# A change to a kernel

A Trainium2 kernel in raw Bass for eight cores. Each change is traced through the code before it is run; then its result is given, and at the end why.

## The inputs

From the reference program:

~~~python
kernel_name = 'mk_seq_preln_d1_jaxref_1024_80472a'
def setup_inputs(seed: int = 0):
    np.random.seed(seed)
    _w = jnp.asarray
    def _L0_attn_setup():
        import jax, jax.numpy as jnp
        import numpy as np
        B, S, D, H, DH, FF = (4, 4096, 1024, 16, 64, 4096)
        EPS = 1e-06
        def _layer_norm(x, g, b):
            m = jnp.mean(x, axis=-1, keepdims=True)
            v = jnp.mean(jnp.square(x - m), axis=-1, keepdims=True)
            return (x - m) * jax.lax.rsqrt(v + 1e-05) * g + b
        key = jax.random.key(seed)
        ks = jax.random.split(key, 8)
        s = 0.02
        return {'src': jax.random.normal(ks[0], (B, S, D), dtype=jnp.float32), 'Wq': jax.random.normal(ks[1], (D, H * DH), dtype=jnp.float32) * s, 'bq': jnp.zeros((H * DH,), jnp.float32), 'Wk': jax.random.normal(ks[2], (D, H * DH), dtype=jnp.float32) * s, 'bk': jnp.zeros((H * DH,), jnp.float32), 'Wv': jax.random.normal(ks[3], (D, H * DH), dtype=jnp.float32) * s, 'bv': jnp.zeros((H * DH,), jnp.float32), 'Wo': jax.random.normal(ks[4], (H * DH, D), dtype=jnp.float32) * s, 'bo': jnp.zeros((D,), jnp.float32), 'W1': jax.random.normal(ks[5], (D, FF), dtype=jnp.float32) * s, 'b1': jnp.zeros((FF,), jnp.float32), 'W2': jax.random.normal(ks[6], (FF, D), dtype=jnp.float32) * s, 'b2': jnp.zeros((D,), jnp.float32), 'g1': jnp.ones((D,), jnp.float32), 'be1': jnp.zeros((D,), jnp.float32), 'g2': jnp.ones((D,), jnp.float32), 'be2': jnp.zeros((D,), jnp.float32)}
    _L0_attn_in = _L0_attn_setup()
    def _L0_ffn_setup():
        import jax, jax.numpy as jnp
        import numpy as np
        R = 64
        key = jax.random.key(seed)
        k1, k2, k3 = jax.random.split(key, 3)
        B, S, D_IN, D_OUT = (8, 4096, 1024, 1024)
        x = jax.random.normal(k1, (B, S, D_IN), dtype=jnp.float32)
        weight = jax.random.normal(k2, (D_OUT, D_IN), dtype=jnp.float32) * (1.0 / np.sqrt(D_IN))
        disha = jax.random.normal(k3, (R, D_OUT), dtype=jnp.float32) * 0.01
        return {'x': x, 'weight': weight, 'disha': disha}
    _L0_ffn_in = _L0_ffn_setup()
    _d = {
        "L0_attn_src": _L0_attn_in["src"],
        "L0_attn_Wq": _L0_attn_in["Wq"],
        "L0_attn_bq": _L0_attn_in["bq"],
        "L0_attn_Wk": _L0_attn_in["Wk"],
        "L0_attn_bk": _L0_attn_in["bk"],
        "L0_attn_Wv": _L0_attn_in["Wv"],
        "L0_attn_bv": _L0_attn_in["bv"],
        "L0_attn_Wo": _L0_attn_in["Wo"],
        "L0_attn_bo": _L0_attn_in["bo"],
        "L0_attn_W1": _L0_attn_in["W1"],
        "L0_attn_b1": _L0_attn_in["b1"],
        "L0_attn_W2": _L0_attn_in["W2"],
        "L0_attn_b2": _L0_attn_in["b2"],
        "L0_attn_g1": _L0_attn_in["g1"],
        "L0_attn_be1": _L0_attn_in["be1"],
        "L0_attn_g2": _L0_attn_in["g2"],
        "L0_attn_be2": _L0_attn_in["be2"],
        "L0_ffn_weight": _L0_ffn_in["weight"],
        "L0_ffn_disha": _L0_ffn_in["disha"],
    }
    _x0 = _d["L0_attn_src"]
    _d["L0_attn_src"] = jax.random.normal(jax.random.fold_in(jax.random.key(seed), 1), (8, 4096, 1024), dtype=_x0.dtype)
    del _x0
    return _d
~~~

## The kernel

This version passes the check below. Parts that the changes do not touch are left out, as marked.

~~~python
import contextlib
import numpy as np
import ml_dtypes
import concourse.bass as bass
import concourse.mybir as mybir
from concourse.bass_utils import run_bass_kernel_spmd
F32 = mybir.dt.float32
BF16 = mybir.dt.bfloat16
U8 = mybir.dt.uint8
AF = mybir.ActivationFunctionType
ALU = mybir.AluOpType
S, D, P, T, H, DH, FF = 4096, 1024, 128, 32, 16, 64, 4096
NCH = D // P
NFCH = FF // P
NSUP = T // 2
NG = T // 4
HALF = 512
EPS_LN = 1e-5
EPS_Z = 1e-6
BF = np.dtype(ml_dtypes.bfloat16)
def build_nc():
    nc = bass.Bass("TRN2", target_bir_lowering=False, dynamic_dma_scratch_size=2048)
    x_d = nc.dram_tensor("x", [S, D], F32, kind="ExternalInput").ap()
    wq_d = nc.dram_tensor("Wq", [D, D], F32, kind="ExternalInput").ap()
    wk_d = nc.dram_tensor("Wk", [D, D], F32, kind="ExternalInput").ap()
    wv_d = nc.dram_tensor("Wv", [D, D], F32, kind="ExternalInput").ap()
    wo_d = nc.dram_tensor("Wo", [D, D], F32, kind="ExternalInput").ap()
    w1_d = nc.dram_tensor("W1", [D, FF], F32, kind="ExternalInput").ap()
    w2_d = nc.dram_tensor("W2", [FF, D], F32, kind="ExternalInput").ap()
    wf_d = nc.dram_tensor("WfT", [D, D], F32, kind="ExternalInput").ap()
    dsh_d = nc.dram_tensor("disha2", [P, D], F32, kind="ExternalInput").ap()
    bqc_d = nc.dram_tensor("bqc", [P, NCH], F32, kind="ExternalInput").ap()
    bvc_d = nc.dram_tensor("bvc", [P, NCH], F32, kind="ExternalInput").ap()
    b1_d = nc.dram_tensor("b1c", [P, NFCH], F32, kind="ExternalInput").ap()
    bkb_d = nc.dram_tensor("bkr", [P, D], F32, kind="ExternalInput").ap()
    bob_d = nc.dram_tensor("bor", [P, D], F32, kind="ExternalInput").ap()
    b2b_d = nc.dram_tensor("b2r", [P, D], F32, kind="ExternalInput").ap()
    g1_d = nc.dram_tensor("g1r", [P, D], F32, kind="ExternalInput").ap()
    be1_d = nc.dram_tensor("be1r", [P, D], F32, kind="ExternalInput").ap()
    g2_d = nc.dram_tensor("g2r", [P, D], F32, kind="ExternalInput").ap()
    be2_d = nc.dram_tensor("be2r", [P, D], F32, kind="ExternalInput").ap()
    idb_d = nc.dram_tensor("identb", [P, P], BF16, kind="ExternalInput").ap()
    one_d = nc.dram_tensor("onesb", [P, P], BF16, kind="ExternalInput").ap()
    out_d = nc.dram_tensor("out", [S, D], F32, kind="ExternalOutput").ap()
    qt_d = nc.dram_tensor("qt_s", [NSUP, P, 2, NCH, P], BF16, kind="Internal").ap()
    xb_d = nc.dram_tensor("xb_s", [T, P, D], F32, kind="Internal").ap()
    ARENA = 227072
    es = contextlib.ExitStack()
    with es:
        arena = es.enter_context(nc.sbuf_tensor("arena", [P, ARENA], U8))
        av = arena.ap()
        def VF(off, n):
            return av[:, off:off + 4 * n].bitcast(F32)
        def VB(off, n):
            return av[:, off:off + 2 * n].bitcast(BF16)
        def chunks(v):
            return v.rearrange("p (c s) -> p c s", c=NCH)
        w2_v = [VB(2048 * c, D) for c in range(NFCH)]
        REG = [65536 + 16384 * r for r in range(6)]
# ... lines 60 to 62 left out
        wk_v = chunks(VB(REG[1], NCH * D))
        wv_v = chunks(VB(REG[4], NCH * D))
        wq_v = chunks(VB(REG[5], NCH * D))
        wo_v = chunks(VB(REG[2], NCH * D))
        W = 163840
        srcT = [chunks(VB(REG[3], NCH * 512)), chunks(VB(REG[3] + 8192, NCH * 512)),
                chunks(VB(W + 53248, NCH * 512))]
        xbuf = [VF(W, D), VF(W + 4096, D)]
        zf = VF(W + 8192, D)
        kacc = VF(W + 12288, D)
        xbst = VF(W + 16384, D)
        be2b = VF(W + 20480, D)
        kbf = [VB(W + 24576, D), VB(W + 26624, D)]
        vbf = [VB(W + 28672, D), VB(W + 30720, D)]
        srcbf = [VB(W + 32768, D), VB(W + 34816, D)]
        kahi, kalo = srcbf
        qst = [VB(W + 36864 + 4096 * h, 2 * D).rearrange("p (u c s) -> p u c s", u=4, c=4)
               for h in range(2)]
        zq = [VB(2048 * 31, 512), VB(2048 * 31 + 1024, 512)]
        bk1b = VF(W + 45056, D)
        eq = [VB(W + 49152, 512), VB(W + 50176, 512)]
        ebf = VB(W + 51200, D)
        slot = [VF(W + 4096 * k, D) for k in range(6)]
        g1b, be1b = VF(W + 24576, D), VF(W + 28672, D)
        bob = VB(W + 57344, D)
        nb = VB(W + 34816, D)
        g2b = VF(W + 36864, D)
        dsh2 = g2b
        x1T = [chunks(VB(W + 45056, NCH * 256)), chunks(VB(W + 40960, NCH * 256))]
# ... lines 92 to 99 left out
        onesb = VB(o + 256, P)
        b1c = VF(o + 512, NFCH)
        mrc = VF(o + 640, 2 * T).rearrange("p (k t) -> p k t", k=2)
        m0c, r0c = VF(o + 640, T), VF(o + 768, T)
        nm0c = VF(o + 896, T)
        bqc, bq1c = VF(o + 1024, NCH), VF(o + 1056, NCH)
        bvc, kscol = VF(o + 1088, NCH), VF(o + 1120, NCH)
        bnst = [VF(o + 1152 + 48 * k, 12).rearrange("p (k n) -> p k n", k=2) for k in range(6)]
# ... lines 108 to 117 left out
        psY = es.enter_context(nc.psum_tensor("psY", [P, 2048], F32))
        psH = es.enter_context(nc.psum_tensor("psH", [P, 1024], F32))
        psS = es.enter_context(nc.psum_tensor("psS", [P, 1024], F32))
        psK, psV = psY[:, 0:1024], psY[:, 1024:2048]
# ... lines 122 to 124 left out
        sbf = [psS.ap().bitcast(BF16)[:, 1024 * k:1024 * (k + 1)] for k in range(2)]
        psT = sbf[1]
        ps_ks = sbank[1][:, 0:NCH]
        def sema(name):
            return es.enter_context(nc.semaphore(name))
        s_id, s_const, s_rows = sema("id_in"), sema("const_in"), sema("rows_in")
        s_wk, s_wv, s_wq, s_wo = sema("wk_in"), sema("wv_in"), sema("wq_in"), sema("wo_in")
        s_w2, s_w1 = sema("w2_in"), [sema("w1_in%d" % j) for j in range(4)]
        s_x = [sema("x_in0"), sema("x_in1")]
        s_xbst = sema("xb_out")
        s_qst, s_q = [sema("qt_out0"), sema("qt_out1")], sema("qt_in")
        s_q1, s_g1, s_g2, s_bo, s_b2 = (sema("qt1_in"), sema("g1_in"), sema("g2_in"),
                                        sema("bo_in"), sema("b2_in"))
        s_xs, s_xb = [sema("xs_in0"), sema("xs_in1")], sema("xb_in")
        s_wf, s_dsh = [sema("wf_in0"), sema("wf_in1")], sema("dsh_in")
        s_out = [sema("out0"), sema("out1")]
        a_mem, a_bn, a_var, a_ln, a_rstd = (sema("a_mem"), sema("a_bn"), sema("a_var"),
                                            sema("a_ln"), sema("a_rstd"))
        a_src, a_tr, a_ev, a_k, a_v, a_z = (sema("a_src"), sema("a_tr"), sema("a_ev"),
                                            sema("a_k"), sema("a_v"), sema("a_z"))
        a_ke, a_kb, a_vb, a_kv, a_ks, a_xb = (sema("a_ke"), sema("a_kb"), sema("a_vb"),
                                              sema("a_kv"), sema("a_ks"), sema("a_xb"))
# ... lines 147 to 166 left out
        def home(j, sub):
            return slot[2 * (j % 3) + sub]
        def side(j):
            return slot[2 * ((j + 2) % 3) + 1]
        def ring(j, k):
            return slot[2 * (j % 3) + 1][:, HALF * (k % 2):HALF * (k % 2 + 1)]
        def qbuf(j):
            return qs1 if j == 1 else qs
        q_last = [sbank[0], ybank[2], sbank[0], ybank[3]]
        def q_bank(n):
            return sbank[0] if n < NCH * (NG - 2) else q_last[n % 4]
        def sync_a(sy):
            sy.dma_start(identb[:, :], idb_d).then_inc(s_id, 16)
            for t in range(T):
                if t >= 2:
                    sy.wait_ge(a_xb, t - 1)
                    sy.dma_start(xb_d[t - 2], xbst[:, :]).then_inc(s_xbst, 16)
                    sy.wait_ge(a_src, t - 1)
                sy.dma_start(xbuf[t % 2][:, :], x_d[t * P:(t + 1) * P, :]).then_inc(s_x[t % 2], 16)
                if t == 1:
                    for dst, src in [(bqc, bqc_d), (bk1b, bkb_d)]:
                        sy.dma_start(dst[:, :], src).then_inc(s_const, 16)
                    for dst, src in [(be2b, be2_d), (onesb, one_d), (b1c, b1_d), (bvc, bvc_d)]:
                        sy.dma_start(dst[:, :], src).then_inc(s_rows, 16)
            for t in (T - 2, T - 1):
                sy.wait_ge(a_xb, t + 1)
                sy.dma_start(xb_d[t], xbst[:, :]).then_inc(s_xbst, 16)
        def pool_a(gp):
            def x_be2(t):
                gp.wait_ge(s_x[t % 2], 16 * (t // 2 + 1))
                if t >= 1:
                    gp.wait_ge(s_xbst, 16 * t)
                else:
                    gp.wait_ge(s_rows, 64)
                gp.tensor_tensor(xbst[:, :], xbuf[t % 2][:, :], be2b[:, :], ALU.add).then_inc(a_xb, 1)
            def k_sum(t):
                gp.wait_ge(a_kb, t + 1)
                if t == 0:
                    gp.tensor_copy(kacc[:, :], kbf[0][:, :]).then_inc(a_ks, 1)
                else:
                    gp.wait_ge(a_ks, t)
                    gp.tensor_tensor(kacc[:, :], kacc[:, :], kbf[t % 2][:, :],
                                     ALU.add).then_inc(a_ks, 1)
            for w in range(NCH):
                gp.dma_start(wk_v[:, w, :], wk_d[w * P:(w + 1) * P, :]).then_inc(s_wk, 16)
            for w in range(NCH):
                gp.dma_start(wv_v[:, w, :], wv_d[w * P:(w + 1) * P, :]).then_inc(s_wv, 16)
            for w in range(NCH):
                gp.dma_start(wq_v[:, w, :], wq_d[w * P:(w + 1) * P, :]).then_inc(s_wq, 16)
            x_be2(0)
            x_be2(1)
            for t in range(T):
                if t + 2 < T:
                    x_be2(t + 2)
                k_sum(t)
                if t < NFCH - 1:
                    gp.dma_start(w2_v[t][:, :], w2_d[t * P:(t + 1) * P, :]).then_inc(s_w2, 16)
                if t < NCH:
                    gp.dma_start(wo_v[:, t, :], wo_d[t * P:(t + 1) * P, :]).then_inc(s_wo, 16)
                elif t < 2 * NCH:
                    w = t - NCH
                    gp.dma_start(w1_v[0][:, w, :],
                                 w1_d[w * P:(w + 1) * P, 0:D]).then_inc(s_w1[0], 16)
        def q_exp(sc, n):
            c = n % NCH
            sc.wait_ge(a_q, n + 1)
            if n >= 2:
                sc.wait_ge(a_qt, n - 1)
            sc.activation(eq[n % 2][:, :], q_bank(n), AF.Exp, bias=bqc[:, c:c + 1])
            sc.activation(zq[n % 2][:, :], q_bank(n), AF.Identity,
                          bias=bq1c[:, c:c + 1]).then_inc(a_qe, 1)
        def q_store(eng, g, h):
            eng.wait_ge(a_qt, NCH * g + 4 * (h + 1))
            for u in range(2):
                eng.dma_start(qt_d[2 * g + u][:, :, 4 * h:4 * h + 4, :],
                              qst[h][:, 2 * u:2 * u + 2, :, :]).then_inc(s_qst[h], 16)
        def act_a(sc):
            def rstd(t):
                sc.wait_ge(a_var, t + 1)
                sc.activation(r0c[:, t:t + 1], r0c[:, t:t + 1], AF.Ln, bias=EPS_LN).then_inc(a_ln, 1)
                sc.wait_ge(a_ln, t + 1)
                sc.activation(r0c[:, t:t + 1], r0c[:, t:t + 1], AF.Exp,
                              scale=-0.5).then_inc(a_rstd, 1)
            def k_exp(t):
                sc.wait_ge(a_z, t + 1)
                if t >= 1:
                    sc.wait_ge(a_kb, t)
                sc.activation(ebf[:, :], zf[:, :], AF.Exp, bias=-1.0).then_inc(a_ke, 1)
            def v_out(t):
                sc.wait_ge(a_v, t + 1)
                if t >= 2:
                    sc.wait_ge(a_kv, t - 1)
                sc.activation(vbf[t % 2][:, :], psV, AF.Copy).then_inc(a_vb, 1)
            def evac(t):
                g, lo = t // 4, (t % 4) * P
                sc.wait_ge(a_tr, t + 1)
                if g >= 3:
                    sc.wait_ge(a_q, NCH * (g - 2))
                sc.activation(srcT[g % 3][:, :, lo:lo + P], chunks(psT), AF.Copy).then_inc(a_ev, 1)
            sc.wait_ge(a_mem, 3)
            rstd(0)
            rstd(1)
            evac(0)
            for t in range(T):
                if t + 1 < T:
                    evac(t + 1)
                if t + 2 < T:
                    rstd(t + 2)
                if 7 <= t < T - 4 and t % 4 == 3:
                    q_store(sc, t // 4 - 1, 0)
                if t >= 9 and t % 4 == 1:
                    q_store(sc, t // 4 - 2, 1)
                if t == 4:
                    sc.wait_ge(a_mem, 6)
                k_exp(t)
                if 4 <= t < T - 4:
                    q_exp(sc, 2 * (t - 4))
                v_out(t)
                if 4 <= t < T - 4:
                    q_exp(sc, 2 * (t - 4) + 1)
        def q_out(v, n):
            g, c = n // NCH, n % NCH
            v.wait_ge(a_qe, n + 1)
            if c % 4 == 0 and g >= 1:
                v.wait_ge(s_qst[c // 4], 32 * g)
            v.scalar_tensor_tensor(qst[c // 4][:, :, c % 4, :],
                                   eq[n % 2][:, :].rearrange("p (u s) -> p u s", u=4), 1.0,
                                   zq[n % 2][:, :].rearrange("p (u s) -> p u s", u=4),
                                   ALU.min, ALU.max).then_inc(a_qt, 1)
        def dve_a(v):
            def stats(t):
                p = t % 2
                v.wait_ge(s_x[p], 16 * (t // 2 + 1))
                if t >= 2:
                    v.wait_ge(a_var, t - 1)
                v.bn_stats(bnst[p][:, 0, :], xbuf[p][:, 0:512])
                v.bn_stats(bnst[p][:, 1, :], xbuf[p][:, 512:1024]).then_inc(a_bn, 1)
                v.wait_ge(a_bn, t + 1)
                v.bn_aggr(mrc[:, :, t], bnst[p][:, :, :]).then_inc(a_var, 1)
            def norm(t):
                if t >= 2:
                    v.wait_ge(a_tr, t - 1)
                v.wait_ge(a_rstd, t + 1)
                v.tensor_scalar(srcbf[t % 2][:, :], xbuf[t % 2][:, :], m0c[:, t:t + 1],
                                r0c[:, t:t + 1], ALU.subtract, ALU.mult).then_inc(a_src, 1)
            def k_in(t):
                v.wait_ge(a_k, t + 1)
                if t >= 1:
                    v.wait_ge(a_kb, t)
                else:
                    v.wait_ge(a_mem, 6)
                v.tensor_tensor(zf[:, :], psK, bk1b[:, :], ALU.add).then_inc(a_z, 1)
            def k_out(t):
                v.wait_ge(a_ke, t + 1)
                if t >= 2:
                    v.wait_ge(a_kv, t - 1)
                    v.wait_ge(a_ks, t - 1)
                v.scalar_tensor_tensor(kbf[t % 2][:, :], ebf[:, :], 1.0, zf[:, :], ALU.min,
                                       ALU.max).then_inc(a_kb, 1)
            v.memset(ec[:, 0:1], EPS_LN).then_inc(a_mem, 1)
            v.memset(km1[:, 0:1], -1.0).then_inc(a_mem, 1)
            v.memset(kez[:, 0:1], EPS_Z).then_inc(a_mem, 1)
            v.memset(mhc[:, 0:1], -0.5).then_inc(a_mem, 1)
            stats(0)
            stats(1)
            norm(0)
            norm(1)
            v.wait_ge(s_const, 32)
            v.tensor_scalar(bk1b[:, :], bk1b[:, :], 1.0, None, ALU.add).then_inc(a_mem, 1)
            v.tensor_scalar(bq1c[:, :], bqc[:, :], 1.0, None, ALU.add).then_inc(a_mem, 1)
            stats(2)
            for t in range(T):
                if t + 2 < T:
                    norm(t + 2)
                k_in(t)
                k_out(t)
                if 4 <= t < T - 4:
                    q_out(v, 2 * (t - 4))
                if t + 3 < T:
                    stats(t + 3)
                if 4 <= t < T - 4:
                    q_out(v, 2 * (t - 4) + 1)
        def q_proj(te, n):
            g, c = n // NCH, n % NCH
            if n < NCH * (NG - 2):
                if n >= 1:
                    te.wait_ge(a_qe, n)
            elif n % 2 == 0:
                te.wait_ge(a_qe, n - 1 if n > NCH * (NG - 2) else n)
            elif n < NCH * (NG - 2) + 4:
                te.wait_ge(a_vb, T)
            else:
                te.wait_ge(a_qe, n - 3)
            for w in range(NCH):
                ii = te.matmul(q_bank(n), wq_v[:, w, c * P:(c + 1) * P], srcT[g % 3][:, w, :],
                               start=(w == 0), stop=(w == NCH - 1))
            ii.then_inc(a_q, 1)
        def kv_sum(te, t):
            te.wait_ge(a_kb, t + 1)
            te.wait_ge(a_vb, t + 1)
            for c in range(NCH):
                ii = te.matmul(psH[:, c * P:(c + 1) * P], vbf[t % 2][:, c * P:(c + 1) * P],
                               kbf[t % 2][:, c * P:(c + 1) * P],
                               start=(t == 0 and c in (0, 4)), stop=(t == T - 1 and c in (3, 7)))
            ii.then_inc(a_kv, 1)
        def pe_a(te):
            def src_tr(t):
                te.wait_ge(a_src, t + 1)
                if t >= 1:
                    te.wait_ge(a_ev, t)
                else:
                    te.wait_ge(s_id, 16)
                for c in range(NCH):
                    ii = te.transpose(psT[:, c * P:(c + 1) * P],
                                      srcbf[t % 2][:, c * P:(c + 1) * P], identb[:, :])
                ii.then_inc(a_tr, 1)
            def proj(t, ps, wgt, done):
                lo = (t % 4) * P
                for w in range(NCH):
                    for nh in range(2):
                        ii = te.matmul(ps[:, nh * 512:(nh + 1) * 512],
                                       srcT[(t // 4) % 3][:, w, lo:lo + P],
                                       wgt[:, w, nh * 512:(nh + 1) * 512],
                                       start=(w == 0), stop=(w == NCH - 1))
                ii.then_inc(done, 1)
            src_tr(0)
            for t in range(T):
                if t + 1 < T:
                    src_tr(t + 1)
                te.wait_ge(a_ev, t + 1)
                if t == 0:
                    te.wait_ge(s_wk, 16 * NCH)
                else:
                    te.wait_ge(a_z, t)
                proj(t, psK, wk_v, a_k)
                if t == 4:
                    te.wait_ge(s_wq, 16 * NCH)
                if 4 <= t < T - 4:
                    q_proj(te, 2 * (t - 4))
                if t == 0:
                    te.wait_ge(s_wv, 16 * NCH)
                else:
                    te.wait_ge(a_vb, t)
                proj(t, psV, wv_v, a_v)
                if 4 <= t < T - 4:
                    q_proj(te, 2 * (t - 4) + 1)
                if t >= 1:
                    kv_sum(te, t - 1)
        def x_in(sy, j, sub):
            sy.dma_start(home(j, sub)[:, :], x_d[(2 * j + sub) * P:(2 * j + sub + 1) * P, :]
                         ).then_inc(s_xs[sub], 16)
        def src_norm(sc, j, sub):
            t = 2 * j + sub
            sc.wait_ge(s_xs[sub], 16 * (j + 1))
            sc.activation(home(j, sub)[:, :], home(j, sub)[:, :], AF.Identity,
                          bias=nm0c[:, t:t + 1], scale=r0c[:, t:t + 1]).then_inc(b_src, 1)
        def bo_add(gp, j, sub):
            gp.wait_ge(b_src, 2 * j + sub + 1)
            gp.tensor_tensor(home(j, sub)[:, :], home(j, sub)[:, :], bob[:, :],
                             ALU.add).then_inc(b_bo, 1)
        def attn(te, j, sub, nh, bank):
            for c in range(NCH):
                ii = te.matmul(bank, qbuf(j)[:, sub, c, :],
                               m_v[:, c, nh * HALF:(nh + 1) * HALF], start=(c == 0),
                               stop=(c == NCH - 1))
            ii.then_inc(b_at, 1)
        def t_add(v, j, sub, nh, bank):
            half = home(j, sub)[:, nh * HALF:(nh + 1) * HALF]
            v.wait_ge(b_at, 4 * j + 2 * sub + nh + 1)
            v.wait_ge(b_bo, 2 * j + sub + 1)
            v.tensor_tensor(half, bank, half, ALU.add).then_inc(b_t, 1)
        def t_stats(v, j, sub):
            n = 2 * j + sub + 1
            v.wait_ge(b_t, 2 * n)
            v.bn_stats(bnst[sub][:, 0, :], home(j, sub)[:, 0:512])
            v.bn_stats(bnst[sub][:, 1, :], home(j, sub)[:, 512:1024]).then_inc(b_bnt, 1)
            v.wait_ge(b_bnt, n)
            v.bn_aggr(mvt[sub][:, :], bnst[sub][:, :, :]).then_inc(b_mvt, 1)
        def t_rstd(gp, j, sub):
            gp.wait_ge(b_mvt, 2 * j + sub + 1)
            gp.tensor_scalar(rt[sub][:, :], mvt[sub][:, 1:2], EPS_LN, None,
                             ALU.add).then_inc(b_et, 1)
            gp.wait_ge(b_et, 2 * j + sub + 1)
            gp.tensor_tensor(rt[sub][:, :], rt[sub][:, :], mhc[:, :], ALU.pow).then_inc(b_rt, 1)
        def x1(v, j, sub):
# ... lines 452 to 457 left out
            v.scalar_tensor_tensor(hm[:, :], hm[:, :], rt[sub][:, 0:1], be1b[:, :], ALU.mult,
                                   ALU.add).then_inc(b_x1, 1)
        def x1_cast(sc, j, sub):
            sc.wait_ge(b_x1, 2 * j + sub + 1)
# ... lines 462 to 465 left out
            elif j == 1:
                sc.wait_ge(b_tx, 2)
            sc.activation(nb[:, :], home(j, sub)[:, :], AF.Copy).then_inc(b_x1b, 1)
        def b2_add(gp, j, sub):
            gp.wait_ge(b_x1b, 2 * j + sub + 1)
            gp.tensor_tensor(home(j, sub)[:, :], home(j, sub)[:, :], b2b[:, :],
                             ALU.add).then_inc(b_b2, 1)
        def x1_tr(te, j, sub, bank):
            te.wait_ge(b_x1b, 2 * j + sub + 1)
            for c in range(NCH):
                ii = te.transpose(bank[:, c * P:(c + 1) * P], nb[:, c * P:(c + 1) * P],
                                  identb[:, :])
            ii.then_inc(b_tx, 1)
        def x1_out(sc, j, sub, bank):
            sc.wait_ge(b_tx, 2 * j + sub + 1)
            if j >= 2:
# ... lines 482 to 485 left out
            sc.activation(x1T[j % 2][:, :, sub * P:(sub + 1) * P], chunks(bank),
                          AF.Copy).then_inc(b_xT, 1)
        def q_in(sy, j):
            sy.dma_start(qs[:, :, :, :], qt_d[j]).then_inc(s_q, 16)
        def den(te, j, k, bank, done):
            for c in (2 * k, 2 * k + 1):
                lo = 256 * (c % 2)
                ii = te.matmul(bank[:, lo:lo + 256].rearrange("p (u s) -> p u s", u=2),
                               ksb[:, c, :], qbuf(j)[:, :, c, :], start=(c % 2 == 0),
                               stop=(c % 2 == 1))
            ii.then_inc(done, 1)
        def den_out(sc, j, k, bank):
            sc.wait_ge(b_den, 4 * (j - 2) + k + 1)
            if k >= 2:
                sc.wait_ge(b_qh, 4 * (j - 2) + k - 1)
            elif j >= 3:
                sc.wait_ge(s_out[1], 16 * (j - 2))
            sc.activation(ring(j, k), bank, AF.Identity, bias=EPS_Z).then_inc(b_de, 1)
        def q_hat(v, j, k, z, done):
            pair = qbuf(j)[:, :, 2 * k:2 * k + 2, :].rearrange("p u c s -> p c u s")
            v.tensor_tensor(pair, pair, z.rearrange("p (c u s) -> p c u s", c=2, u=2),
                            ALU.mult).then_inc(done, 1)
        def q_scale(v, j, k):
            n = 4 * (j - 2) + k + 1
            v.wait_ge(b_de, n)
            v.reciprocal(ring(j, k), ring(j, k)).then_inc(b_rc, 1)
            v.wait_ge(b_rc, n)
            q_hat(v, j, k, ring(j, k), b_qh)
        def xb_in(sy, j, sub):
            sy.dma_start(side(j)[:, :], xb_d[2 * j + sub]).then_inc(s_xb, 16)
        def u_add(v, j, k):
            half = home(j, k // 2)[:, (k % 2) * HALF:(k % 2 + 1) * HALF]
            v.wait_ge(b_yd, 4 * j + k + 1)
            v.wait_ge(b_b2, 2 * j + k // 2 + 1)
            v.tensor_tensor(half, ybank[k], half, ALU.add).then_inc(b_u, 1)
        def u_stats(v, j, sub):
            n = 2 * j + sub + 1
            v.wait_ge(b_u, 2 * n)
            v.bn_stats(bnst[2 + sub][:, 0, :], home(j, sub)[:, 0:512])
            v.bn_stats(bnst[2 + sub][:, 1, :], home(j, sub)[:, 512:1024]).then_inc(b_bnu, 1)
            v.wait_ge(b_bnu, n)
            v.bn_aggr(mvu[sub][:, :], bnst[2 + sub][:, :, :]).then_inc(b_mvu, 1)
        def u_rstd(gp, j, sub):
            gp.wait_ge(b_mvu, 2 * j + sub + 1)
            gp.tensor_scalar(ru[sub][:, :], mvu[sub][:, 1:2], EPS_LN, None,
                             ALU.add).then_inc(b_eu, 1)
            gp.wait_ge(b_eu, 2 * j + sub + 1)
            gp.tensor_tensor(ru[sub][:, :], ru[sub][:, :], mhc[:, :], ALU.pow).then_inc(b_ru, 1)
# ... lines 534 to 540 left out
        def xa(v, j, sub):
# ... lines 542 to 545 left out
            v.scalar_tensor_tensor(hm[:, :], hm[:, :], ru[sub][:, 0:1], side(j)[:, :], ALU.mult,
                                   ALU.add).then_inc(b_xa, 1)
            v.wait_ge(b_xa, n)
            v.bn_stats(bnst[4 + sub][:, 0, :], hm[:, 0:512])
            v.bn_stats(bnst[4 + sub][:, 1, :], hm[:, 512:1024]).then_inc(b_bnx, 1)
            v.wait_ge(b_bnx, n)
            v.bn_aggr(mvx[sub][:, :], bnst[4 + sub][:, :, :]).then_inc(b_mvx, 1)
        def x_rstd(gp, j, sub):
            gp.wait_ge(b_mvx, 2 * j + sub + 1)
            gp.tensor_scalar(rx[sub][:, :], mvx[sub][:, 1:2], EPS_LN, None,
                             ALU.add).then_inc(b_ex, 1)
            gp.wait_ge(b_ex, 2 * j + sub + 1)
            gp.tensor_tensor(rx[sub][:, :], rx[sub][:, :], mhc[:, :], ALU.pow).then_inc(b_rx, 1)
        def n_norm(v, j, sub):
            n = 2 * j + sub + 1
            v.wait_ge(b_rx, n)
            if sub == 0:
                v.wait_ge(b_tx, min(2 * j + 4, 2 * NSUP))
            else:
                v.wait_ge(b_tn, 2 * j + 1)
            v.tensor_scalar(nb[:, :], home(j, sub)[:, :], mvx[sub][:, 0:1], rx[sub][:, 0:1],
                            ALU.subtract, ALU.mult).then_inc(b_n, 1)
        def n_tr(te, j, sub, bank):
            te.wait_ge(b_n, 2 * j + sub + 1)
            for c in range(NCH):
                ii = te.transpose(bank[:, c * P:(c + 1) * P], nb[:, c * P:(c + 1) * P],
                                  identb[:, :])
            ii.then_inc(b_tn, 1)
        def n_out(sc, j, sub, bank):
            n = 2 * j + sub + 1
            sc.wait_ge(b_tn, n)
            if n >= 2:
                sc.wait_ge(b_wf, 2 * (n - 1))
            sc.activation(nT[:, :, :], chunks(bank), AF.Copy).then_inc(b_nT, 1)
        def final(te, j, sub, nh, bank):
            te.wait_ge(b_nT, 2 * j + sub + 1)
            for c in range(NCH):
                ii = te.matmul(bank, nT[:, c, :], wf_v[:, c, nh * HALF:(nh + 1) * HALF],
                               start=(c == 0), stop=(c == NCH - 1))
            ii.then_inc(b_wf, 1)
        def o_add(v, j, sub, nh, bank):
            half = home(j, sub)[:, nh * HALF:(nh + 1) * HALF]
            v.wait_ge(b_wf, 4 * j + 2 * sub + nh + 1)
            v.tensor_tensor(half, bank, half, ALU.add).then_inc(b_o, 1)
        def o_store(sy, j, sub):
            t = 2 * j + sub
            sy.wait_ge(b_o, 2 * t + 2)
            sy.dma_start(out_d[t * P:(t + 1) * P, :], home(j, sub)[:, :]).then_inc(s_out[sub], 16)
# ... lines 594 to 597 left out
        def sync_f(sy):
            sy.wait_ge(a_src, T)
            sy.wait_ge(a_xb, T)
            x_in(sy, 0, 0)
            x_in(sy, 0, 1)
            sy.wait_ge(a_kb, T)
            sy.wait_ge(a_q, Q0)
            q_in(sy, 0)
            sy.dma_start(qs1[:, :, :, :], qt_d[1]).then_inc(s_q1, 16)
            sy.wait_ge(a_kv, T)
            sy.wait_ge(a_ks, T)
            sy.dma_start(g1b[:, :], g1_d).then_inc(s_g1, 16)
            sy.dma_start(be1b[:, :], be1_d).then_inc(s_g1, 16)
# ... lines 611 to 613 left out
            sy.wait_ge(b_src, 2)
            x_in(sy, 1, 0)
            x_in(sy, 1, 1)
            q_store(sy, NG - 2, 1)
            q_store(sy, NG - 1, 0)
            q_store(sy, NG - 1, 1)
            sy.wait_ge(s_xbst, 16 * T)
        def pool_f(gp):
            gp.wait_ge(a_mem, 6)
            gp.wait_ge(a_q, Q0)
            gp.dma_start(bob[:, :], bob_d).then_inc(s_bo, 16)
            gp.wait_ge(a_k, T)
            for w in range(NCH):
                gp.dma_start(w1_v[1][:, w, :],
                             w1_d[w * P:(w + 1) * P, D:2 * D]).then_inc(s_w1[1], 16)
            gp.wait_ge(f_ks, 1)
            gp.dma_start(b2b[:, :], b2b_d).then_inc(s_b2, 16)
            gp.wait_ge(s_bo, 16)
            bo_add(gp, 0, 0)
            bo_add(gp, 0, 1)
            gp.wait_ge(f_m, 16)
            for w in range(NCH):
                gp.dma_start(w1_v[2][:, w, :],
                             w1_d[w * P:(w + 1) * P, 2 * D:3 * D]).then_inc(s_w1[2], 16)
            t_rstd(gp, 0, 0)
            bo_add(gp, 1, 0)
            t_rstd(gp, 0, 1)
            bo_add(gp, 1, 1)
            gp.wait_ge(s_b2, 16)
            b2_add(gp, 0, 0)
            b2_add(gp, 0, 1)
            gp.wait_ge(a_q, NCH * NG)
            gp.wait_ge(a_qt, NCH * NG)
            gp.dma_start(w2_v[NFCH - 1][:, :],
                         w2_d[(NFCH - 1) * P:NFCH * P, :]).then_inc(s_w2, 16)
            for w in range(NCH):
                gp.dma_start(w1_v[3][:, w, :],
                             w1_d[w * P:(w + 1) * P, 3 * D:4 * D]).then_inc(s_w1[3], 16)
        def act_f(sc):
            def m_out(j):
                c, nh = j // 2, j % 2
                sc.wait_ge(f_m, j + 1)
                sc.activation(m_v[:, c, nh * HALF:(nh + 1) * HALF], mbank[j % 4],
                              AF.Copy).then_inc(f_me, 1)
            def z_inv(j, k, bank):
                n = 4 * j + k + 1
                sc.wait_ge(f_den, n)
                if n >= 3:
                    sc.wait_ge(f_q, n - 2)
                sc.activation(zring[k % 2], bank, AF.Ln, bias=EPS_Z).then_inc(f_ln, 1)
                sc.wait_ge(f_ln, n)
                sc.activation(zring[k % 2], zring[k % 2], AF.Exp, scale=-1.0).then_inc(f_z, 1)
            q_exp(sc, Q0)
            q_exp(sc, Q0 + 1)
# ... lines 668 to 691 left out
        def dve_f(v):
            def m_out(j):
                c, nh = j // 2, j % 2
                v.wait_ge(f_m, j + 1)
                v.tensor_copy(m_v[:, c, nh * HALF:(nh + 1) * HALF], mbank[j % 4]).then_inc(f_md, 1)
            def z_mul(j, k):
                v.wait_ge(f_z, 4 * j + k + 1)
                q_hat(v, j, k, zring[k % 2], f_q)
# ... lines 700 to 877 left out
        def y_done(n):
            return n + 1 - (n + 1) // NFCH
# ... lines 880 to 1048 left out
        LAST = NSUP - 1
        def sync_e(sy):
            sy.wait_ge(b_xa, 2 * LAST + 1)
            xb_in(sy, LAST, 1)
            o_store(sy, LAST, 0)
            o_store(sy, LAST, 1)
            sy.wait_ge(s_out[0], 16 * NSUP)
            sy.wait_ge(s_out[1], 16 * NSUP)
        def pool_e(gp):
            u_rstd(gp, LAST, 0)
            u_rstd(gp, LAST, 1)
            x_rstd(gp, LAST, 0)
            x_rstd(gp, LAST, 1)
        def act_e(sc):
            n_out(sc, LAST, 0, sbf[0])
            n_out(sc, LAST, 1, sbf[1])
# ... lines 1065 to 1093 left out
            def _(sy):
                sync_a(sy)
                sync_f(sy)
                for i in range(NSUP):
                    sync_b(sy, i)
                sync_e(sy)
            @blk.gpsimd
            def _(gp):
                pool_a(gp)
                pool_f(gp)
                for i in range(NSUP):
                    pool_b(gp, i)
                pool_e(gp)
            @blk.scalar
            def _(sc):
                act_a(sc)
                act_f(sc)
                for i in range(NSUP):
                    act_b(sc, i)
                act_e(sc)
            @blk.vector
            def _(v):
                dve_a(v)
                dve_f(v)
                for i in range(NSUP):
                    dve_b(v, i)
                dve_e(v)
            @blk.tensor
            def _(te):
                pe_a(te)
                pe_f(te)
                for i in range(NSUP):
                    pe_b(te, i)
                pe_e(te)
    return nc
def kernel(**inputs):
    x = np.asarray(inputs["L0_attn_src"], dtype=np.float32)
    B = x.shape[0]
    w = {k: np.asarray(v, dtype=np.float32) for k, v in inputs.items()}
    def rows(name):
        return np.ascontiguousarray(np.broadcast_to(w[name], (P, D)))
    def cols(name, n):
        return np.ascontiguousarray(w[name].reshape(n, P).T)
# ... lines 1137 to 1159 left out
~~~

## The check

Each version is built for the chip and then run in the instruction-level simulator with its race detector on. The run must end, and the outputs must be finite and agree with the reference within bounds. A version can fail by a data race, a semaphore race, a deadlock, NaN or inf, wrong values, a read of memory that it has not written, or a refusal by the build. The simulator fills memory that was never written with NaN and refuses most reads of bytes that still belong to an earlier tile.

## Change 1, to the kernel above

~~~diff
--- before.py
+++ after.py
@@ -82,6 +82,9 @@
         bk1b = VF(W + 45056, D)
         eq = [VB(W + 49152, 512), VB(W + 50176, 512)]
         ebf = VB(W + 51200, D)
+        xe = [VF(2048 * (16 + 2 * k), D) for k in range(6)]
+        kx = [VB(2048 * 28, D), VB(2048 * 29, D)]
+        zf1, ebf1 = VF(2048 * 14, D), VB(2048 * 30, D)
         slot = [VF(W + 4096 * k, D) for k in range(6)]
         g1b, be1b = VF(W + 24576, D), VF(W + 28672, D)
         bob = VB(W + 57344, D)
@@ -128,9 +131,13 @@
         def sema(name):
             return es.enter_context(nc.semaphore(name))
         s_id, s_const, s_rows = sema("id_in"), sema("const_in"), sema("rows_in")
-        s_wk, s_wv, s_wq, s_wo = sema("wk_in"), sema("wv_in"), sema("wq_in"), sema("wo_in")
+        s_wk = [sema("wk_in%d" % w) for w in range(NCH)]
+        s_wv = [sema("wv_in%d" % w) for w in range(NCH)]
+        s_wq, s_wo = sema("wq_in"), sema("wo_in")
         s_w2, s_w1 = sema("w2_in"), [sema("w1_in%d" % j) for j in range(4)]
         s_x = [sema("x_in0"), sema("x_in1")]
+        s_xe = [sema("xe_in%d" % k) for k in range(6)]
+        s_x01, s_xeo = [sema("x0_out"), sema("x1_out")], sema("xe_out")
         s_xbst = sema("xb_out")
         s_qst, s_q = [sema("qt_out0"), sema("qt_out1")], sema("qt_in")
         s_q1, s_g1, s_g2, s_bo, s_b2 = (sema("qt1_in"), sema("g1_in"), sema("g2_in"),
@@ -172,53 +179,103 @@
             return slot[2 * (j % 3) + 1][:, HALF * (k % 2):HALF * (k % 2 + 1)]
         def qbuf(j):
             return qs1 if j == 1 else qs
+        def k_bank(t):
+            return [psK, psV, psH.ap(), psK][t] if t < 4 else psK
+        def v_bank(t):
+            return [psV, psH.ap(), psK, psV][t] if t < 4 else psV
         q_last = [sbank[0], ybank[2], sbank[0], ybank[3]]
         def q_bank(n):
             return sbank[0] if n < NCH * (NG - 2) else q_last[n % 4]
+        def x_buf(t):
+            return xe[t - 2] if 2 <= t < 8 else xbuf[t % 2]
+        def k_buf(t):
+            return kx[t - 2] if t in (2, 3) else kbf[t % 2]
+        def z_buf(t):
+            return zf1 if t in (1, 3) else zf
+        def e_buf(t):
+            return ebf1 if t in (1, 3) else ebf
+        def x_done(eng, t):
+            if 2 <= t < 8:
+                eng.wait_ge(s_xe[t - 2], 16)
+            else:
+                eng.wait_ge(s_x[t % 2], 16 if t < 2 else 16 * (t // 2 - 2))
+        def k_free(eng, t, done):
+            if t >= 6:
+                eng.wait_ge(done, t - 1)
+            elif t >= 4:
+                eng.wait_ge(done, t - 3)
         def sync_a(sy):
+            def x_load(t):
+                sy.dma_start(x_buf(t)[:, :], x_d[t * P:(t + 1) * P, :]
+                             ).then_inc(s_xe[t - 2] if 2 <= t < 8 else s_x[t % 2], 16)
+            def x_keep(t):
+                sy.wait_ge(a_xb, t + 1)
+                if t >= 8:
+                    sy.dma_start(xb_d[t], xbst[:, :]).then_inc(s_xbst, 16)
+                else:
+                    sy.dma_start(xb_d[t], x_buf(t)[:, :]
+                                 ).then_inc(s_x01[t] if t < 2 else s_xeo, 16)
+            x_load(0)
             sy.dma_start(identb[:, :], idb_d).then_inc(s_id, 16)
-            for t in range(T):
-                if t >= 2:
-                    sy.wait_ge(a_xb, t - 1)
-                    sy.dma_start(xb_d[t - 2], xbst[:, :]).then_inc(s_xbst, 16)
-                    sy.wait_ge(a_src, t - 1)
-                sy.dma_start(xbuf[t % 2][:, :], x_d[t * P:(t + 1) * P, :]).then_inc(s_x[t % 2], 16)
+            for t in range(1, 4):
+                x_load(t)
+            for dst, src in [(bqc, bqc_d), (bk1b, bkb_d)]:
+                sy.dma_start(dst[:, :], src).then_inc(s_const, 16)
+            sy.wait_ge(s_wk[NCH - 1], 16)
+            x_load(4)
+            x_load(5)
+            sy.wait_ge(s_wv[NCH - 1], 16)
+            for dst, src in [(be2b, be2_d), (onesb, one_d), (b1c, b1_d), (bvc, bvc_d)]:
+                sy.dma_start(dst[:, :], src).then_inc(s_rows, 16)
+            x_load(6)
+            x_load(7)
+            for t in range(8):
+                x_keep(t)
                 if t == 1:
-                    for dst, src in [(bqc, bqc_d), (bk1b, bkb_d)]:
-                        sy.dma_start(dst[:, :], src).then_inc(s_const, 16)
-                    for dst, src in [(be2b, be2_d), (onesb, one_d), (b1c, b1_d), (bvc, bvc_d)]:
-                        sy.dma_start(dst[:, :], src).then_inc(s_rows, 16)
+                    for u in range(2):
+                        sy.wait_ge(s_x01[u], 16)
+                        sy.wait_ge(a_src, u + 1)
+                        x_load(8 + u)
+            for t in range(10, T):
+                x_keep(t - 2)
+                sy.wait_ge(a_src, t - 1)
+                x_load(t)
             for t in (T - 2, T - 1):
-                sy.wait_ge(a_xb, t + 1)
-                sy.dma_start(xb_d[t], xbst[:, :]).then_inc(s_xbst, 16)
+                x_keep(t)
         def pool_a(gp):
             def x_be2(t):
-                gp.wait_ge(s_x[t % 2], 16 * (t // 2 + 1))
-                if t >= 1:
-                    gp.wait_ge(s_xbst, 16 * t)
-                else:
+                x_done(gp, t)
+                if t == 0:
                     gp.wait_ge(s_rows, 64)
-                gp.tensor_tensor(xbst[:, :], xbuf[t % 2][:, :], be2b[:, :], ALU.add).then_inc(a_xb, 1)
+                if t >= 9:
+                    gp.wait_ge(s_xbst, 16 * (t - 8))
+                if t < 8:
+                    gp.wait_ge(a_src, t + 1)
+                gp.tensor_tensor(xbst[:, :] if t >= 8 else x_buf(t)[:, :], x_buf(t)[:, :],
+                                 be2b[:, :], ALU.add).then_inc(a_xb, 1)
             def k_sum(t):
                 gp.wait_ge(a_kb, t + 1)
                 if t == 0:
                     gp.tensor_copy(kacc[:, :], kbf[0][:, :]).then_inc(a_ks, 1)
                 else:
                     gp.wait_ge(a_ks, t)
-                    gp.tensor_tensor(kacc[:, :], kacc[:, :], kbf[t % 2][:, :],
+                    gp.tensor_tensor(kacc[:, :], kacc[:, :], k_buf(t)[:, :],
                                      ALU.add).then_inc(a_ks, 1)
             for w in range(NCH):
-                gp.dma_start(wk_v[:, w, :], wk_d[w * P:(w + 1) * P, :]).then_inc(s_wk, 16)
+                gp.dma_start(wk_v[:, w, :], wk_d[w * P:(w + 1) * P, :]).then_inc(s_wk[w], 16)
             for w in range(NCH):
-                gp.dma_start(wv_v[:, w, :], wv_d[w * P:(w + 1) * P, :]).then_inc(s_wv, 16)
+                gp.dma_start(wv_v[:, w, :], wv_d[w * P:(w + 1) * P, :]).then_inc(s_wv[w], 16)
             for w in range(NCH):
                 gp.dma_start(wq_v[:, w, :], wq_d[w * P:(w + 1) * P, :]).then_inc(s_wq, 16)
+            for t in range(4):
+                k_sum(t)
             x_be2(0)
             x_be2(1)
             for t in range(T):
                 if t + 2 < T:
                     x_be2(t + 2)
-                k_sum(t)
+                if t >= 4:
+                    k_sum(t)
                 if t < NFCH - 1:
                     gp.dma_start(w2_v[t][:, :], w2_d[t * P:(t + 1) * P, :]).then_inc(s_w2, 16)
                 if t < NCH:
@@ -249,14 +306,16 @@
                               scale=-0.5).then_inc(a_rstd, 1)
             def k_exp(t):
                 sc.wait_ge(a_z, t + 1)
-                if t >= 1:
+                if t >= 4:
                     sc.wait_ge(a_kb, t)
-                sc.activation(ebf[:, :], zf[:, :], AF.Exp, bias=-1.0).then_inc(a_ke, 1)
+                elif t >= 2:
+                    sc.wait_ge(a_kb, t - 1)
+                sc.activation(e_buf(t)[:, :], z_buf(t)[:, :], AF.Exp, bias=-1.0).then_inc(a_ke, 1)
             def v_out(t):
                 sc.wait_ge(a_v, t + 1)
                 if t >= 2:
                     sc.wait_ge(a_kv, t - 1)
-                sc.activation(vbf[t % 2][:, :], psV, AF.Copy).then_inc(a_vb, 1)
+                sc.activation(vbf[t % 2][:, :], v_bank(t), AF.Copy).then_inc(a_vb, 1)
             def evac(t):
                 g, lo = t // 4, (t % 4) * P
                 sc.wait_ge(a_tr, t + 1)
@@ -267,8 +326,24 @@
             rstd(0)
             rstd(1)
             evac(0)
-            for t in range(T):
-                if t + 1 < T:
+            evac(1)
+            rstd(2)
+            rstd(3)
+            evac(2)
+            evac(3)
+            for t in range(4):
+                k_exp(t)
+            rstd(4)
+            rstd(5)
+            v_out(0)
+            v_out(1)
+            evac(4)
+            v_out(2)
+            v_out(3)
+            evac(5)
+            sc.wait_ge(a_mem, 6)
+            for t in range(4, T):
+                if 5 <= t < T - 1:
                     evac(t + 1)
                 if t + 2 < T:
                     rstd(t + 2)
@@ -276,13 +351,13 @@
                     q_store(sc, t // 4 - 1, 0)
                 if t >= 9 and t % 4 == 1:
                     q_store(sc, t // 4 - 2, 1)
-                if t == 4:
-                    sc.wait_ge(a_mem, 6)
                 k_exp(t)
-                if 4 <= t < T - 4:
+                if 5 <= t < T - 4:
                     q_exp(sc, 2 * (t - 4))
                 v_out(t)
-                if 4 <= t < T - 4:
+                if t == 4:
+                    q_exp(sc, 0)
+                if t < T - 4:
                     q_exp(sc, 2 * (t - 4) + 1)
         def q_out(v, n):
             g, c = n // NCH, n % NCH
@@ -296,32 +371,33 @@
         def dve_a(v):
             def stats(t):
                 p = t % 2
-                v.wait_ge(s_x[p], 16 * (t // 2 + 1))
+                x_done(v, t)
                 if t >= 2:
                     v.wait_ge(a_var, t - 1)
-                v.bn_stats(bnst[p][:, 0, :], xbuf[p][:, 0:512])
-                v.bn_stats(bnst[p][:, 1, :], xbuf[p][:, 512:1024]).then_inc(a_bn, 1)
+                v.bn_stats(bnst[p][:, 0, :], x_buf(t)[:, 0:512])
+                v.bn_stats(bnst[p][:, 1, :], x_buf(t)[:, 512:1024]).then_inc(a_bn, 1)
                 v.wait_ge(a_bn, t + 1)
                 v.bn_aggr(mrc[:, :, t], bnst[p][:, :, :]).then_inc(a_var, 1)
             def norm(t):
                 if t >= 2:
                     v.wait_ge(a_tr, t - 1)
                 v.wait_ge(a_rstd, t + 1)
-                v.tensor_scalar(srcbf[t % 2][:, :], xbuf[t % 2][:, :], m0c[:, t:t + 1],
+                v.tensor_scalar(srcbf[t % 2][:, :], x_buf(t)[:, :], m0c[:, t:t + 1],
                                 r0c[:, t:t + 1], ALU.subtract, ALU.mult).then_inc(a_src, 1)
             def k_in(t):
                 v.wait_ge(a_k, t + 1)
-                if t >= 1:
+                if t >= 4:
                     v.wait_ge(a_kb, t)
-                else:
+                elif t >= 2:
+                    v.wait_ge(a_kb, t - 1)
+                elif t == 0:
                     v.wait_ge(a_mem, 6)
-                v.tensor_tensor(zf[:, :], psK, bk1b[:, :], ALU.add).then_inc(a_z, 1)
+                v.tensor_tensor(z_buf(t)[:, :], k_bank(t), bk1b[:, :], ALU.add).then_inc(a_z, 1)
             def k_out(t):
                 v.wait_ge(a_ke, t + 1)
-                if t >= 2:
-                    v.wait_ge(a_kv, t - 1)
-                    v.wait_ge(a_ks, t - 1)
-                v.scalar_tensor_tensor(kbf[t % 2][:, :], ebf[:, :], 1.0, zf[:, :], ALU.min,
+                k_free(v, t, a_kv)
+                k_free(v, t, a_ks)
+                v.scalar_tensor_tensor(k_buf(t)[:, :], e_buf(t)[:, :], 1.0, z_buf(t)[:, :], ALU.min,
                                        ALU.max).then_inc(a_kb, 1)
             v.memset(ec[:, 0:1], EPS_LN).then_inc(a_mem, 1)
             v.memset(km1[:, 0:1], -1.0).then_inc(a_mem, 1)
@@ -331,20 +407,38 @@
             stats(1)
             norm(0)
             norm(1)
+            stats(2)
+            stats(3)
+            norm(2)
             v.wait_ge(s_const, 32)
             v.tensor_scalar(bk1b[:, :], bk1b[:, :], 1.0, None, ALU.add).then_inc(a_mem, 1)
             v.tensor_scalar(bq1c[:, :], bqc[:, :], 1.0, None, ALU.add).then_inc(a_mem, 1)
-            stats(2)
-            for t in range(T):
-                if t + 2 < T:
+            norm(3)
+            k_in(0)
+            k_in(1)
+            k_out(0)
+            k_in(2)
+            k_out(1)
+            k_in(3)
+            k_out(2)
+            k_out(3)
+            stats(4)
+            stats(5)
+            norm(4)
+            norm(5)
+            for t in range(4, T):
+                if 5 <= t < T - 2:
                     norm(t + 2)
                 k_in(t)
                 k_out(t)
-                if 4 <= t < T - 4:
+                if t == 4:
+                    stats(6)
+                    norm(6)
+                if t < T - 4:
                     q_out(v, 2 * (t - 4))
                 if t + 3 < T:
                     stats(t + 3)
-                if 4 <= t < T - 4:
+                if t < T - 4:
                     q_out(v, 2 * (t - 4) + 1)
         def q_proj(te, n):
             g, c = n // NCH, n % NCH
@@ -366,7 +460,7 @@
             te.wait_ge(a_vb, t + 1)
             for c in range(NCH):
                 ii = te.matmul(psH[:, c * P:(c + 1) * P], vbf[t % 2][:, c * P:(c + 1) * P],
-                               kbf[t % 2][:, c * P:(c + 1) * P],
+                               k_buf(t)[:, c * P:(c + 1) * P],
                                start=(t == 0 and c in (0, 4)), stop=(t == T - 1 and c in (3, 7)))
             ii.then_inc(a_kv, 1)
         def pe_a(te):
@@ -389,29 +483,70 @@
                                        wgt[:, w, nh * 512:(nh + 1) * 512],
                                        start=(w == 0), stop=(w == NCH - 1))
                 ii.then_inc(done, 1)
+            def part(t, w, ps, wgt, done):
+                for nh in range(2):
+                    ii = te.matmul(ps[:, nh * 512:(nh + 1) * 512],
+                                   srcT[0][:, w, t * P:(t + 1) * P],
+                                   wgt[:, w, nh * 512:(nh + 1) * 512],
+                                   start=(w == 0), stop=(w == NCH - 1))
+                if w == NCH - 1:
+                    ii.then_inc(done, 1)
             src_tr(0)
-            for t in range(T):
+            src_tr(1)
+            for w in range(NCH):
+                if w == 0:
+                    te.wait_ge(a_ev, 2)
+                te.wait_ge(s_wk[w], 16)
+                part(0, w, k_bank(0), wk_v, a_k)
+                part(1, w, k_bank(1), wk_v, a_k)
+                if w == 4:
+                    src_tr(2)
+                if w == 5:
+                    te.wait_ge(a_ev, 3)
+                    for u in range(6):
+                        part(2, u, k_bank(2), wk_v, a_k)
+                if w >= 6:
+                    part(2, w, k_bank(2), wk_v, a_k)
+            src_tr(3)
+            te.wait_ge(a_ev, 4)
+            te.wait_ge(a_z, 1)
+            proj(3, k_bank(3), wk_v, a_k)
+            te.wait_ge(a_z, 3)
+            for w in range(NCH):
+                te.wait_ge(s_wv[w], 16)
+                part(0, w, v_bank(0), wv_v, a_v)
+                part(1, w, v_bank(1), wv_v, a_v)
+            src_tr(4)
+            te.wait_ge(a_z, 4)
+            proj(2, v_bank(2), wv_v, a_v)
+            te.wait_ge(a_vb, 2)
+            kv_sum(te, 0)
+            proj(3, v_bank(3), wv_v, a_v)
+            kv_sum(te, 1)
+            src_tr(5)
+            te.wait_ge(a_ev, 5)
+            te.wait_ge(a_vb, 3)
+            proj(4, psK, wk_v, a_k)
+            kv_sum(te, 2)
+            te.wait_ge(a_vb, 4)
+            proj(4, psV, wv_v, a_v)
+            kv_sum(te, 3)
+            te.wait_ge(s_wq, 16 * NCH)
+            q_proj(te, 0)
+            q_proj(te, 1)
+            for t in range(5, T):
                 if t + 1 < T:
                     src_tr(t + 1)
                 te.wait_ge(a_ev, t + 1)
-                if t == 0:
-                    te.wait_ge(s_wk, 16 * NCH)
-                else:
-                    te.wait_ge(a_z, t)
+                te.wait_ge(a_z, t)
                 proj(t, psK, wk_v, a_k)
-                if t == 4:
-                    te.wait_ge(s_wq, 16 * NCH)
-                if 4 <= t < T - 4:
+                if t < T - 4:
                     q_proj(te, 2 * (t - 4))
-                if t == 0:
-                    te.wait_ge(s_wv, 16 * NCH)
-                else:
-                    te.wait_ge(a_vb, t)
+                te.wait_ge(a_vb, t)
                 proj(t, psV, wv_v, a_v)
-                if 4 <= t < T - 4:
+                if t < T - 4:
                     q_proj(te, 2 * (t - 4) + 1)
-                if t >= 1:
-                    kv_sum(te, t - 1)
+                kv_sum(te, t - 1)
         def x_in(sy, j, sub):
             sy.dma_start(home(j, sub)[:, :], x_d[(2 * j + sub) * P:(2 * j + sub + 1) * P, :]
                          ).then_inc(s_xs[sub], 16)
@@ -617,7 +752,8 @@
             q_store(sy, NG - 2, 1)
             q_store(sy, NG - 1, 0)
             q_store(sy, NG - 1, 1)
-            sy.wait_ge(s_xbst, 16 * T)
+            sy.wait_ge(s_xbst, 16 * (T - 8))
+            sy.wait_ge(s_xeo, 16 * 6)
         def pool_f(gp):
             gp.wait_ge(a_mem, 6)
             gp.wait_ge(a_q, Q0)
~~~

### Trace

1. The hunks, in order.
 - Views: `xe[0..5]` at 2048*16 up to 2048*28, `kx` at 2048*28 and 2048*29, `zf1` at 2048*14 to 2048*16, `ebf1` at 2048*30. All lie over `w2_v`.
 - Semaphores: `s_wk` and `s_wv` become eight each; `s_xe[6]`, `s_x01[2]`, `s_xeo` are new.
 - Helpers: `k_bank`, `v_bank`, `x_buf`, `k_buf`, `z_buf`, `e_buf`, `x_done`, `k_free`.
 - `sync_a`: tiles 2..7 load into `xe`; tiles 0..7 are stored to `xb_d` from their own buffers.
 - `pool_a`: `x_be2` in place for t < 8; `k_sum(0..3)` first.
 - `act_a`: unrolled head, loop from t=4.
 - `dve_a`: unrolled head, loop from t=4, with `stats(6)` and `norm(6)` inside trip 4.
 - `kv_sum`, `pe_a`: `k_buf`, `part`, unrolled head, loop from t=5.
 - `sync_f`: waits `s_xbst` 16*24 and `s_xeo` 96.

2. Bytes. `xe` covers 32768..57343, `kx` 57344..61439, `ebf1` 61440..63487, and `zq` starts at 63488. `zf1` covers 28672..32767. Nothing among the new names overlaps, and `REG[0]` starts at 65536. Their later owner is the `w2_v[t]` load in Pool trip t.

3. Loads and counts. x0 and x8 share `s_x[0]`. `x_done` for t=8 wants 16*(4-2)=32, for t=10 it wants 48, and for t=30 it wants 16*13=208, which is x0 plus the twelve even tiles 8..30. x8 is issued after `sy.wait_ge(s_x01[0], 16)`, whose store followed x0, so no two loads fill one count there. The six `xe` loads have a semaphore each.

4. In-place `x_be2(2)`: can it overwrite `xe[0]` before the statistics and the norm have read it? It waits `a_src` 3. `norm(2)` waits `a_rstd` 3, which came through `a_var` 3, so both readers are done. `x_keep(2)` waits `a_xb` 3.

5. PSUM turns in the head. K of tiles 0,1,2,3 goes to psK, psV, psH, psK. `te.wait_ge(a_z, 1)` precedes K(3). V(0) into psV and V(1) into psH follow `te.wait_ge(a_z, 3)`. V(2) into psK follows `a_z` 4. `kv_sum(0)` into psH and V(3) into psV both follow `a_vb` 2, so `v_out(0)` and `v_out(1)` have read. K(4) follows `a_vb` 3 and V(4) follows `a_vb` 4. The first `kv_sum` has `start` at c 0 and 4, one per bank, after the V(1) groups ended. The interleaved `part` groups use separate banks. These turns are ordered.

6. kbf turns. `k_free(4)` wants 1, `k_free(5)` wants 2, `k_free(6)` wants 5, matching tile 4 as the previous user of `kbf[0]`. `k_in(2)` rewrites `zf` after `a_kb` 1; `k_exp(3)` rewrites `ebf1` after `a_kb` 2.

7. Head, queues against each other. ScalarE runs rstd 0,1, evac 0,1, rstd 2,3, evac 2,3, then `k_exp(0..3)`. VectorE runs stats 0,1, norm 0,1, stats 2,3, norm 2, norm 3, then the k steps.
 - `rstd(3)` needs `a_var` 4 from `stats(3)`, issued before `norm(2)`: met.
 - `evac(2)` needs `src_tr(2)` at w=4 on TensorE, which needs only `a_src` 3, `a_ev` 2 and weights: met.
 - `evac(3)` needs `src_tr(3)` after the w loop: met. `proj(3)` needs `a_ev` 4 and `a_z` 1: both arrive.
 - `k_exp(0)` to `k_exp(3)` alternate with `k_in` and `k_out`; `k_in(3)` wants `a_k` 4 and `a_kb` 2: met.
 - Then ScalarE wants `a_var` 5 and 6 from `stats(4)` and `stats(5)`, issued right after `k_out(3)`: met.
 - `evac(4)` wants `src_tr(4)`, placed before TensorE's `a_vb` 2 wait. `v_out(2)` wants `a_kv` 1 and `v_out(3)` wants `a_kv` 2: both come. `evac(5)` wants `norm(5)`, reachable.
 - `a_mem` reaches 6 and ScalarE enters the loop at t=4.

8. Trip 4 on ScalarE. `if 5 <= t < T - 1` skips evac. Next comes `if t + 2 < T: rstd(t + 2)`, so `rstd(6)`, whose first line is `sc.wait_ge(a_var, t + 1)`, that is `a_var` 7. The two `q_store` conditions are false. Only afterwards comes `k_exp(4)`, which increments `a_ke` to 5.

9. Who raises `a_var` to 7? Only `stats` increments it, once per call. VectorE's calls before its loop are stats 0, 1, 2, 3, 4, 5, so `a_var` is 6. Trip 4 on VectorE reads:
 `k_in(t)`
 `k_out(t)`
 `if t == 4: stats(6)`.
 `k_in(4)` wants `a_k` 5 and `a_kb` 4, both available. `k_out(4)` begins with `v.wait_ge(a_ke, t + 1)`, so `a_ke` 5, while `a_ke` stands at 4 after `k_exp(3)`.

10. Can anything break the circle? ScalarE at `rstd(6)` waits for `stats(6)`. VectorE at `k_out(4)` waits for `k_exp(4)`, which stands behind `rstd(6)` in ScalarE's strict FIFO queue. No other printed phase-a call increments `a_var` or `a_ke`, and the left-out functions come later in both queues (`act_f`, `dve_f`). The hunks, read together with the printed kernel, show every line from the loop header to the `q_store` lines, so no statement hides between. In the kernel before the change, `stats(t + 3)` of trip t-1 fed `rstd(t + 2)` of trip t; now the same sum for trip 4 sits behind `k_out(4)`. The circle closes on every schedule, with no data dependence.

11. Remaining places. The stores of `xe` count on `s_xeo`, awaited only in `sync_f`, while Pool rewrites `xe[0]` by `w2_v[16]` in trip 16. Pool has by then waited `s_xbst` 160 through `x_be2(18)`, a count of later stores on the same SP queue. The Trainium skill's DMA page says that within one queue of one SDMA engine a later completion shows an earlier descriptor has finished reading, so hardware may be safe; whether the detector credits that is not shown. Trip 16 is not reached in any case: Pool's `k_sum(4)` needs `a_kb` 5, which `k_out(4)` would give. Rewrites of `zf1`, `kx` and `ebf1` by trips 14, 28, 29 and 30 follow `a_kb` and `a_kv` chains.

12. Weighing. The possible hazard over `xe` lies in Pool trips 16..27. The wait circle at tile 4, `a_var` 7 against `a_ke` 5, is certain and comes first. The earlier head shows no unordered access. The forecast is a hang, with ScalarE at `rstd(6)` and VectorE at `k_out(4)`, and the other engines starving behind them.

Verdict before the run: it deadlocks (chance of passing: 3 in 100).

### Result

The version deadlocked.

~~~text
DeadlockException: Deadlock detected!
simulate(): machine quiescent with 5 timeline(s) still parked — deadlock:
  Core 0: ACT waits for DVE, DVE waits for ACT.
  Core 0: ACT is stuck at I-1361 (EventSemaphore, just before kernel.py:303): a_var (Sem156) is 6 and must be >= 7. DVE I-4190 (BNStatsAggregate, kernel.py:380) would add 1, but comes 9 instructions after I-4181, where DVE is stuck; 25 more instructions would add to it.
  Core 0: DVE is stuck at I-4181 (EventSemaphore, just before kernel.py:400): a_ke (Sem165) is 4 and must be >= 5. ACT I-1367 (Activation, kernel.py:313) would add 1, but comes 6 instructions after I-1361, where ACT is stuck; 27 more instructions would add to it.
  Core 0: PL is stuck at I-521 (EventSemaphore, just before kernel.py:254): a_src (Sem159) is 6 and must be >= 7. DVE I-4193 (TensorScalarPtr, kernel.py:385) would add 1, but comes 12 instructions after I-4181, where DVE is stuck; 25 more instructions would add to it.
  Core 0: PE is stuck at I-6767 (EventSemaphore, just before kernel.py:455): a_qe (Sem172) is 0 and must be >= 1. ACT I-1373 (Activation, kernel.py:293) would add 1, but comes 12 instructions after I-1361, where ACT is stuck; 63 more instructions would add to it.
  Core 0: SP is stuck at I-80 (EventSemaphore, just before kernel.py:216): a_xb (Sem170) is 6 and must be >= 7. PL I-522 (TensorTensor, kernel.py:254) would add 1, but comes 1 instruction after I-521, where PL is stuck; 25 more instructions would add to it.
~~~

## Trying a fix

Steps 8 to 10 hold: ACT stops in `rstd(6)` with `a_var` 6 of 7, DVE in `k_out(4)` with `a_ke` 4 of 5. `rstd(6)` must follow `k_exp(4)`, matching `stats(6)` after `k_out(4)`; this keeps the new VectorE order.

~~~diff
--- before.py
+++ after.py
@@ -346,5 +346,5 @@
                 if 5 <= t < T - 1:
                     evac(t + 1)
-                if t + 2 < T:
+                if 5 <= t < T - 2:
                     rstd(t + 2)
                 if 7 <= t < T - 4 and t % 4 == 3:
@@ -353,4 +353,6 @@
                     q_store(sc, t // 4 - 2, 1)
                 k_exp(t)
+                if t == 4:
+                    rstd(6)
                 if 5 <= t < T - 4:
                     q_exp(sc, 2 * (t - 4))
~~~

`k_exp(4)` releases `k_out(4)`, `stats(6)` releases `rstd(6)`, and `norm(6)` then releases Pool and `src_tr(6)`. `rstd(7)` in trip 5 finds `stats(7)` from trip 4, so no second circle shows. Counts stay unchanged. The remaining risk is the `w2_v[16]` load over `xe[0]`, ordered after its store's read through later SP stores counted by `s_xbst`; their equal shapes make the same rings likely. Chance of passing: 84 in 100.

The patched version passed the check.

The run confirms the reordered trip 4 and shows no fault behind it; the patched version was not run on a chip. The patch cures the fault and adds no wait, giving up only the place of `rstd(6)` ahead of `k_exp(4)`. Moving `stats(6)` ahead of `k_in(4)` would break the circle too. The pass does not settle the forecast's ring argument over `xe[0]` for a chip.

## Why change 1 failed

Each engine takes its instructions in program order, so a wait must not stand ahead of an increment that its own producer needs first. The rule comes from the code and each engine's instruction order; the PSUM skill page of the Trainium skill calls the ScalarE and VectorE queues strict FIFO. Before the change, VectorE issued `stats(t + 2)` in trip t-1, ahead of `k_out(t)`, which protected these lines. A chip would hang as well (not run).

The trace in hindsight. The forecast was right, and steps 8 to 10 decided it. Step 10 says "The circle closes on every schedule, with no data dependence", which the message bears out. It set aside left-out functions because they come later in both queues, which the printed engine blocks show.

Step 11 left a doubt over Pool's `w2_v` loads rewriting `xe` while the stores counted on `s_xeo` are awaited only in `sync_f`. Its list of the other rewrites leaves out trip 15: by step 2 `zf1` also covers the bytes of `w2_v[15]`, and the `a_kb` wait in Pool's `k_sum(15)` orders that load as well. The failing run stops before all of these loads. The patched version keeps those lines and passes, so the checker accepts them; that settles nothing about a chip, where step 11 rests on the DMA page's statement about one queue of one SDMA engine.

To carry over. When a software-pipelined loop is peeled and one engine's producer (here `stats(6)`) moves later within a trip, recheck on the other engine that the wait for it does not stand ahead of the increment that producer's queue needs first.
